# A change to a kernel

A Trainium2 kernel in raw Bass. Each change is traced through the code before it is run; then its result is given, and at the end why.

## The inputs

The reference program's inputs, by name, type and shape:

~~~text
L0_attn_hidden_states: float32 [4, 256, 512]
L0_attn_Wq: float32 [4096, 512]
L0_attn_bq: float32 [4096]
L0_attn_Wk: float32 [1024, 512]
L0_attn_bk: float32 [1024]
L0_attn_Wv: float32 [1024, 512]
L0_attn_bv: float32 [1024]
L0_attn_Wo: float32 [512, 4096]
L0_attn_M: float32 [8, 128, 128]
L0_attn_z: float32 [8, 128]
L0_ffn_W_base: float32 [512, 512]
L0_ffn_b_base: float32 [512]
L0_ffn_W_router: float32 [8, 512]
L0_ffn_A: float32 [8, 16, 512]
L0_ffn_B: float32 [8, 512, 16]
L1_attn_in_proj_w: float32 [18560, 512]
L1_attn_conv_w: float32 [10240, 1, 4]
L1_attn_conv_b: float32 [10240]
L1_attn_dt_bias: float32 [128]
L1_attn_A_log: float32 [128]
L1_attn_D: float32 [128]
L1_attn_norm_w: float32 [8192]
L1_attn_out_proj_w: float32 [512, 8192]
L1_ffn_W_up: float32 [512, 512]
L1_ffn_gate_w: float32 [4, 512]
L1_ffn_expert_bias: float32 [4]
L1_ffn_lora_A: float32 [4, 8, 512]
L1_ffn_lora_B: float32 [4, 512, 8]
~~~

## The kernel

This version passes the check below. Parts that the changes do not touch are left out, as marked.

~~~python
import concourse.bass as bass
import numpy as np
from concourse import mybir
from contextlib import ExitStack
F32 = mybir.dt.float32
F32R = mybir.dt.float32r
ALU = mybir.AluOpType
ACT = mybir.ActivationFunctionType
AX = mybir.AxisListType
P = 128
TOKENS, DIM = 1024, 512
NT = TOKENS // P
# ... lines 13 to 16 left out
AH, AG = 8, 4
DEN_EPS = 1e-6
SH, SP_, SG = 128, 64, 8
GH = SH // SG
UH = GH // 2
CT = UH * SP_ // P
# ... lines 23 to 25 left out
TAPS = 4
# ... lines 27 to 30 left out
STEPS = 2 * NT
ORDER = [14, 10, 11, 15, 12, 13, 16, 17, 6, 0, 1, 7, 2, 3, 4, 5, 8, 9]
LEAD = 8
# ... lines 34 to 36 left out
def taken(nc, sems, name):
    sems.append(nc.alloc_semaphore(name))
    return sems[-1]
def mixer_kernel(nc, x_in, wq, bq, wo, mt, z, ffn0, ffn1, w_in, w_dt, par, dt_bias, a_log, w_out, out):
    sems = []
    with ExitStack() as ctx:
        def sb(name, shape, dt=F32):
            return ctx.enter_context(nc.sbuf_tensor(name, shape, dt))
# ... lines 45 to 48 left out
        bank = ctx.enter_context(nc.psum_tensor("bank", [P, 8, HALF], F32))
        ident = sb("ident", [P, P])
# ... lines 51 to 55 left out
        ssm_norm = Norm(nc, ctx, sems, "pn", x, ident, bank, xn=xdt)
        with ExitStack() as inner:
# ... lines 58 to 62 left out
            front_block(nc, front_sems, x, xh, xl, ident, bank, x_in, wq, bq, wo, mt, z, w, ssm_norm, w_bufs, w_in, w_sems)
        nc.clear_and_free_semaphores(front_sems)
        with ExitStack() as inner:
            ssm_block(nc, inner, sems, cleared, w_sems, ssm_norm, x_saved, ident, bank, x, xh, xl, xdt, w_bufs, w_in, w_dt, par, dt_bias,
                      a_log, w_out, ncs_dram, ecs_dram, units_dram, ffn1, out)
class Norm:
    def __init__(self, nc, ctx, sems, tag, x, ident, bank, xn=None):
        self.x, self.ident, self.bank = x, ident, bank
        def sb(name, shape, dt=F32):
            return ctx.enter_context(nc.sbuf_tensor(f"{tag}_{name}", shape, dt))
        def sem(name):
            return taken(nc, sems, (f"{tag}_{name}"))
        self.xn = sb("xn", [P, 2, DIM]) if xn is None else xn
        self.stats = sb("stats", [P, NT, 6])
        self.mv = sb("mv", [P, NT, 2])
        self.small = sb("small", [P, 6, NT])
        self.var_ready = sem("var_ready")
        self.sd_ready = sem("sd_ready")
        self.xn_ready = sem("xn_ready")
        self.turned = sem("turned")
        self.hi_ready = sem("hi_ready")
        self.lo_ready = sem("lo_ready")
# ... lines 85 to 87 left out
def rsqrt_vector(nc, dve, link, small, sd_ready, waits=1):
    dve.wait_ge(sd_ready, waits)
    link(nc.vector.reciprocal(small[:, 2, :], small[:, 1, :]))
    link(nc.vector.tensor_tensor(small[:, 3, :], small[:, 2, :], small[:, 2, :], ALU.mult))
# ... lines 92 to 97 stand in the diff
def three_pass(nc, out, ah, al, bh, bl, first, last):
    nc.tensor.matmul(out, ah, bh, start=first, stop=False)
    nc.tensor.matmul(out, ah, bl, start=False, stop=False)
    return nc.tensor.matmul(out, al, bh, start=False, stop=last)
def front_block(nc, sems, x, xh, xl, ident, bank, x_in, wq, bq, wo, mt, z, w, next_norm, w_bufs,
                w_in, w_sems):
    with ExitStack() as ctx:
        def sb(name, shape, dt=F32):
            return ctx.enter_context(nc.sbuf_tensor("a_" + name, shape, dt))
        def sem(name):
            return taken(nc, sems, ("a_" + name))
        n = Norm(nc, ctx, sems, "a", x, ident, bank, xn=sb("xn", [P, NT // 2, DIM]))
        en = Norm(nc, ctx, sems, "e0n", x, ident, bank, xn=n.xn)
        HT = NT // 2
# ... lines 112 to 179 left out
        hw_ready = sem("hw_ready")
        hw_turned = sem("hw_turned")
        hwt_hi = sem("hwt_hi")
# ... lines 183 to 188 stand in the diff
        def mo_bank(h):
            return 4 if h == 0 else 3
        def out_bank(h, t):
# ... lines 192 to 202 left out
        with nc.Block() as block:
            @block.sync
            def _(sp):
# ... lines 206 to 221 left out
                sp.sem_inc(in_hi, LEAD)
                sp.sem_inc(in_split, LEAD)
                sp.sem_inc(in_loaded[0], 16)
                sp.sem_inc(in_loaded[1], 16)
# ... lines 226 to 228 left out
            def _(pool):
                nc.gpsimd.memset(ident[:], 1.0).then_inc(zeroed, 1)
# ... lines 231 to 272 left out
                pool.wait_ge(en.xn_ready, HT)
# ... lines 274 to 276 left out
                pool.wait_ge(en.xn_ready, NT)
# ... lines 278 to 285 left out
            def _(act):
# ... lines 287 to 292 left out
                def root(n, hf):
                    tiles = slice(hf * HT, (hf + 1) * HT)
                    act.wait_ge(n.var_ready, hf + 1)
                    nc.scalar.activation(n.small[:, 1, tiles], n.small[:, 0, tiles], ACT.Sqrt).then_inc(n.sd_ready, 1)
                def high(n, t, first):
                    act.wait_ge(n.turned, t + 1)
# ... lines 299 to 309 left out
                def elu_parts(h, hf):
# ... lines 311 to 315 left out
                    nc.scalar.activation(expq[:, cols], q, ACT.Relu, bias=bq_neg[:, h:h + 1],
                                         scale=-1.0).then_inc(act_chain, 1)
                    act.wait_ge(act_chain, n_half)
                    nc.scalar.activation(expq[:, cols], expq[:, cols], ACT.Exp, scale=-1.0)
                    nc.scalar.activation(reluq[:, cols], q, ACT.Relu, bias=bq_sb[:, h:h + 1]).then_inc(q_read, 1)
# ... lines 321 to 352 left out
                def scale_out(t):
# ... lines 354 to 357 left out
                    nc.scalar.activation(scaled_slot(t), bank[:, out_bank(AH - 1, t), :], ACT.Copy,
                                         scale=rden[:, (AH - 1) % 2, t:t + 1]).then_inc(scaled, 1)
# ... lines 360 to 362 left out
                def exponential(hf):
                    tiles = slice(hf * HT, (hf + 1) * HT)
                    act.wait_ge(logits_ready, hf + 1)
                    nc.scalar.activation(sel[:, 0, tiles, :], sel[:, 0, tiles, :], ACT.Exp).then_inc(probs_ready, 1)
# ... lines 367 to 372 stand in the diff
                act.wait_ge(in_hi, LEAD)
                scale_out(4)
                scale_out(5)
                root(en, 0)
                scale_out(6)
                scale_out(7)
                for t in range(HT):
                    high(en, t, turn_bank(t))
# ... lines 381 to 385 left out
                root(en, 1)
                high_of_hw(0)
                high(en, 4, turn_bank(4))
                high(en, 5, turn_bank(5))
                in_high(LEAD, 1)
                in_high(LEAD + 1, 2)
                read_a(4)
                high(en, 6, turn_bank(6))
                read_a(5)
                high(en, 7, turn_bank(7))
# ... lines 396 to 401 stand in the diff
                high(next_norm, 2, next_bank(2))
                high_of_hw(1)
                high(next_norm, 3, next_bank(3))
                nc.scalar.activation(eps[:], ident[:, 0:1], ACT.Sqrt)
            @block.vector
            def _(dve):
                count = [0]
                def link(ins):
                    count[0] += 1
                    ins.then_inc(chain, 1)
                    dve.wait_ge(chain, count[0])
# ... lines 413 to 425 left out
                def scale(n, hf):
                    tiles = slice(hf * HT, (hf + 1) * HT)
                    rsqrt_vector(nc, dve, link, n.small[:, :, tiles], n.sd_ready, hf + 1)
                    link(nc.vector.scalar_tensor_tensor(out=n.small[:, 4, tiles], in0=n.mv[:, tiles, 0], scalar=-1.0,
                                                        in1=n.small[:, 5, tiles], op0=ALU.mult, op1=ALU.mult))
                def normalise(n, t):
                    if t >= HT:
                        dve.wait_ge(n.turned, t - HT + 1)
                    nc.vector.tensor_scalar(n.xn[:, t % HT, :], x[:, t, :], n.small[:, 5, t:t + 1],
                                            n.small[:, 4, t:t + 1], ALU.mult, ALU.add).then_inc(n.xn_ready, 1)
                def low(n, t, first):
                    dve.wait_ge(n.hi_ready, t + 1)
                    cols = slice(t * P, (t + 1) * P)
                    nc.vector.tensor_tensor(xl[:, :, cols], bank[:, first, :].rearrange("p (k c) -> p k c", k=KT),
                                            f(xh[:, :, cols]), ALU.subtract).then_inc(n.lo_ready, 1)
# ... lines 441 to 461 left out
                def add_out(h, t):
                    dve.wait_ge(out_done, h * NT + t + 1)
                    first, den = out_bank(h, t), rden[:, h % 2, t:t + 1]
                    if h >= FUSED:
                        nc.vector.scalar_tensor_tensor(
                            out=x[:, t, :], in0=bank[:, first, :], scalar=den,
                            in1=x[:, t, :], op0=ALU.mult, op1=ALU.add).then_inc(added, 1)
                    else:
                        link(nc.vector.tensor_scalar(den, bank[:, first, ZC + h:ZC + h + 1], DEN_EPS, None, ALU.add))
                        link(nc.vector.reciprocal(den, den))
                        halves = x[:, t, :].rearrange("p (a c) -> p a c", a=2)
                        nc.vector.scalar_tensor_tensor(
                            out=halves, in0=bank[:, first:first + 2, 0:ZC], scalar=den,
                            in1=halves, op0=ALU.mult, op1=ALU.add).then_inc(added, 1)
                for i in range(1, AH + 2):
# ... lines 477 to 491 left out
                    if i <= AH:
                        h = i - 1
                        if h >= FUSED:
# ... lines 495 to 499 left out
                            nc.vector.reciprocal(rden[:, h % 2, :], rden[:, h % 2, :]).then_inc(rden_ready, 1)
# ... lines 501 to 548 left out
                def add_mixed(t):
                    dve.wait_ge(mixed_done, t + 1)
                    dve.wait_ge(biased, t + 1)
# ... lines 552 to 557 stand in the diff
                    nc.vector.tensor_scalar(n.xn[:, t, :], x[:, t, :], next_norm.small[:, 5, t:t + 1],
                                            next_norm.small[:, 4, t:t + 1], ALU.mult, ALU.add).then_inc(next_norm.xn_ready, 1)
                link(last)
                variances(en, 0)
                scale(en, 0)
                for t in range(HT):
                    normalise(en, t)
                for t in range(HT):
                    low(en, t, turn_bank(t))
                for t in range(HT, NT):
                    add_low_part(t - HT)
                    dve.wait_ge(pool_added, t - HT + 1)
                    last = en.statistics(nc, t)
# ... lines 571 to 573 left out
                variances(en, 1)
                scale(en, 1)
                normalise(en, 4)
                normalise(en, 5)
                low_of_hw(0)
                normalise(en, 6)
                normalise(en, 7)
                low(en, 4, turn_bank(4))
                low(en, 5, turn_bank(5))
                add_mixed(0)
                add_mixed(1)
# ... lines 585 to 599 stand in the diff
                low(next_norm, 1, next_bank(1))
                low_of_hw(1)
                low(next_norm, 2, next_bank(2))
                add_mixed(4)
                low(next_norm, 3, next_bank(3))
                for t in range(HT + 1, NT):
                    add_mixed(t)
            @block.tensor
            def _(pe):
                def turn_norm(t):
                    pe.wait_ge(n.xn_ready, t + 1)
                    if t >= HT:
                        pe.wait_ge(n.lo_ready, t - HT + 1)
# ... lines 613 to 615 left out
                    last.then_inc(n.turned, 1)
# ... lines 617 to 652 left out
                for hf in range(2):
                    for t in range(hf * HT, (hf + 1) * HT):
                        turn_norm(t)
                    pe.wait_ge(n.lo_ready, (hf + 1) * HT)
# ... lines 657 to 692 left out
                def turn_again(t):
                    pe.wait_ge(en.xn_ready, t + 1)
                    if t == 0:
                        pe.wait_ge(rden_ready, 2)
# ... lines 697 to 703 stand in the diff
                    last.then_inc(en.turned, 1)
                def products(t):
                    pe.wait_ge(en.lo_ready, t + 1)
# ... lines 707 to 712 left out
                    tok = slice(t * P, (t + 1) * P)
# ... lines 714 to 719 left out
                def base(t):
                    if t == 0:
                        pe.wait_ge(w.w_lo, 3)
                    if t < 2:
                        pe.wait_ge(en.lo_ready, t + 3)
# ... lines 725 to 728 left out
                    tok = slice(t * P, (t + 1) * P)
# ... lines 730 to 732 left out
                def turn_hw(hf):
                    pe.wait_ge(hw_ready, (hf + 1) * HT)
                    pe.wait_ge(a_read, 4 if hf == 0 else 8)
                    for q in range(HT):
                        last = nc.tensor.transpose(bank[0:ER, 3, q * P:(q + 1) * P], hw[:, hf * HT + q, :], ident[:])
                    last.then_inc(hw_turned, 1)
                def low_rank(t):
                    hf, cols = t // HT, slice(t % HT * P, (t % HT + 1) * P)
                    pe.wait_ge(hwt_ready, hf + 1)
# ... lines 742 to 748 stand in the diff
                        pe.wait_ge(a_read, NT - 1)
                    if t == 3:
                        pe.wait_ge(next_norm.lo_ready, 1)
                    for k in range(KT):
# ... lines 753 to 759 stand in the diff
                    products(t)
                base(0)
                base(1)
# ... lines 763 to 786 left out
                pe.wait_ge(next_norm.lo_ready, HT)
                pe.wait_ge(in_split, LEAD + 1)
                project_half(nc, bank, in_h, in_l, xh, xl, LEAD, 0)
class ExpertWeights:
    def __init__(self, nc, ctx, sems, tag, w_base, w_a, w_router, w_b, bias, experts, rank):
        self.nc, self.sources = nc, (w_base, w_a, w_router, w_b, bias)
        self.experts, self.ER = experts, experts * rank
        def sb(name, shape, dt=F32):
            return ctx.enter_context(nc.sbuf_tensor(f"{tag}_{name}", shape, dt))
# ... lines 796 to 799 left out
        self.bias = sb("bias", [P, bias.shape[-1]])
# ... lines 801 to 803 left out
    def load(self, sp):
        w_base, w_a, w_router, w_b, bias = self.sources
# ... lines 806 to 809 left out
        sp.dma_start(self.bias[:], bias.to_broadcast([P, bias.shape[-1]])).then_inc(self.loaded, 16)
# ... lines 811 to 829 left out
        last = three_pass(nc, bank[:, 2 * (j % 2) + hf, :], w_h[:, j % 2, k, :], w_l[:, j % 2, k, :],
                          xh[:, k, cols], xl[:, k, cols], k == 0, k == KT - 1)
    return last
def ssm_block(nc, ctx, sems, cleared, w_sems, n, x_saved, ident, bank, acc, xh, xl, xdt, w_bufs, w_in, w_dt, par, dt_bias, a_log, w_out,
              ncs_dram, ecs_dram, units_dram, ffn, out):
    def sb(name, shape, dt=F32):
        return ctx.enter_context(nc.sbuf_tensor("m_" + name, shape, dt))
    def sem(name):
        return taken(nc, sems, ("m_" + name))
# ... lines 839 to 850 left out
    z_h = sb("z_h", [P, 2, CT, P], F32R)
# ... lines 852 to 858 left out
    z_l = sb("z_l", [P, 2, CT, P], F32R)
    wo_raw = sb("wo_raw", [P, WO_BUFS, DIM])
    wo_h = sb("wo_h", [P, CT, DIM], F32R)
    wo_l = sb("wo_l", [P, CT, DIM], F32R)
# ... lines 863 to 869 left out
    bias = sb("bias", [P, 1])
# ... lines 871 to 899 left out
    xn = wo_raw
    spare = w_raw[:].rearrange("p a k c -> p (a k c)")
# ... lines 902 to 910 left out
    csmall = small_part(6 * NT).rearrange("p (i t) -> p i t", i=6)
# ... lines 912 to 955 left out
    gate_done = sem("gate_done")
# ... lines 957 to 980 left out
    acc_added = sem("acc_added")
# ... lines 982 to 990 left out
    csd_ready = sem("csd_ready")
# ... lines 992 to 997 left out
    xn_ready = sem("xn_ready")
# ... lines 999 to 1027 left out
    def at(g, s):
        return g * STEPS + (s + 1 + STEPS)
# ... lines 1030 to 1035 left out
    def gate_at(g, m):
        return g * GATES + ((m // TILES) * GATES + gate_index[m % TILES] + 1 + GATES)
# ... lines 1038 to 1043 left out
    def behind(kind, s):
        return kind != "lead" and (s >= 0 or kind != "first")
# ... lines 1046 to 1053 left out
    def made_in(kind, s):
        if not own(kind):
            return []
        if not paired(kind, s):
            return [s]
# ... lines 1059 to 1064 stand in the diff
        return g + s // STEPS, s % STEPS
    def has_tile(kind, m):
        return kind != "last" if m >= LEAD else kind != "lead"
# ... lines 1068 to 1080 left out
    LAST = SG - 1
    HT = NT // 2
# ... lines 1083 to 1098 left out
    with nc.Block() as block:
        @block.sync
        def _(sp):
            sp.wait_ge(cleared, 1)
            sp.dma_start(dt_raw, w_dt.rearrange("p k h -> p (k h)")).then_inc(dt_loaded, 16)
            for counted in (clamped, decay_ready, mt_ready, x_turned, xdt_ready, diag_done, y_ready, sq_ready,
                            sq_summed, z_ready, zh_ready, zl_ready, out_done, acc_added):
                sp.sem_inc(counted, STEPS)
            for counted in (xdd_ready, off_done, off_ready):
                sp.sem_inc(counted, STEPS // 2)
            for counted in (first_tap, conv_done, silu_done):
                sp.sem_inc(counted, LEAD_CONVS)
            sp.sem_inc(gate_done, LEAD_GATES)
            sp.sem_inc(proj_done, LEAD)
# ... lines 1113 to 1132 left out
            def load_experts():
                sp.wait_ge(z_ready, at(LAST, NT - 1))
                sp.wait_ge(w_split, tile_at(LAST, LEAD - 1))
# ... lines 1136 to 1138 left out
                for part in range(3):
                    sp.dma_start(b_raw[part * ER:(part + 1) * ER, :], w_b).then_inc(ew_loaded, 16)
                sp.dma_start(bias_sb, e_bias.to_broadcast([P, E_N])).then_inc(ew_loaded, 16)
            def load_residual():
                sp.wait_ge(x_stored, 16)
                sp.wait_ge(z_ready, at(LAST, NT - 1))
# ... lines 1145 to 1147 left out
            sp.dma_start(bias[:], dt_bias).then_inc(bias_loaded, 16)
            sp.dma_start(alog[:], a_log).then_inc(bias_loaded, 16)
            sp.dma_start(par_all[:], par).then_inc(par_loaded, 16)
            sp.dma_start(x_saved, acc[:]).then_inc(x_stored, 16)
# ... lines 1152 to 1174 left out
            def step(g, s, kind):
# ... lines 1176 to 1188 left out
                for m in EARLY[s] + LATE[s]:
                    if has_tile(kind, m) and has_tile(kind, m + 5):
                        sp.wait_ge(w_split, tile_at(g, m + 2))
                        sp.sem_inc(load_begun, 1)
# ... lines 1193 to 1201 left out
            for t in range(NT):
                sp.wait_ge(added, t + 1)
                sp.dma_start(out[t], acc[:, t, :]).then_inc(stored, 16)
            sp.wait_ge(stored, 16 * NT)
        @block.gpsimd
        def _(pool):
# ... lines 1208 to 1214 left out
            def prepare(s):
                if s == STEPS - 1:
                    pool.wait_ge(units_stored, 16)
                    pool.wait_ge(unit_loaded[0], 16)
                    nc.gpsimd.memset(acc[:], 0.0).then_inc(acc_zeroed, 1)
# ... lines 1220 to 1245 left out
            def step(g, s, kind):
# ... lines 1247 to 1258 left out
                if kind == "last" and s == NT:
                    pool.wait_ge(z_ready, at(LAST, NT - 1))
                    pool.wait_ge(w_split, tile_at(LAST, LEAD - 1))
# ... lines 1262 to 1277 left out
            def add_residual(t):
                pool.wait_ge(xs_loaded[0], 16)
                pool.wait_ge(scaled, t - 1)
                nc.gpsimd.tensor_tensor(acc[:, t, :], acc[:, t, :], xs[:, t, :], ALU.add).then_inc(residual_added, 1)
            run(step, prepare)
            pool.wait_ge(xn_ready, HT)
            pool.wait_ge(ew_hi, 4)
            pool.wait_ge(sq_summed, at(LAST, STEPS - 1))
# ... lines 1286 to 1289 left out
        def _(act):
# ... lines 1291 to 1293 left out
            def evict(g, m):
                act.wait_ge(proj_done, tile_at(g, m))
                n = m % TILES
                src, dst = both(m).rearrange("p a c -> p (a c)"), place(m)
                free = NT - 1 if n >= LEAD else -1
                if is_conv[n]:
                    act.wait_ge(conv_par_ready, g + (2 if n >= LEAD else 1))
                    act.wait_ge(z_ready if ORDER[n] < 2 else y_ready, at(g, free))
                    w = conv_par(m)
                    nc.scalar.activation(dst, src, ACT.Identity, bias=par_conv[:, w + TAPS:w + TAPS + 1],
                                         scale=par_conv[:, w + TAPS - 1:w + TAPS]).then_inc(first_tap, 1)
                else:
                    if ORDER[n] in (8, 9):
                        act.wait_ge(cb_last_done, g + m // TILES + 2)
                        act.wait_ge(cb_across_done, g + m // TILES + 2)
                    else:
                        act.wait_ge(z_ready, at(g, free))
                    nc.scalar.activation(dst, src, ACT.Silu).then_inc(gate_done, 1)
# ... lines 1312 to 1314 left out
            def decay(g, s):
# ... lines 1316 to 1319 left out
                for h in range(UH):
                    own_row = unit[:, half, NT * UH + t * UH + h:NT * UH + t * UH + h + 1]
                    last = nc.scalar.activation(mt[:, s % ROW_BUFS, h, :], mt[:, s % ROW_BUFS, h, :], ACT.Relu,
                                                bias=own_row)
# ... lines 1324 to 1326 left out
                nc.scalar.activation(slot, slot, ACT.Exp, scale=-1.0).then_inc(decay_ready, 1)
            def wo_high(g, half, k):
# ... lines 1329 to 1332 left out
                nc.scalar.activation(wo_h[:, k, :], wo_raw[:, k % WO_BUFS, :], ACT.Identity,
                                     scale=par_dn[:, nw:nw + 1]).then_inc(wo_hi, 1)
# ... lines 1335 to 1337 left out
            nc.scalar.activation(n.small[:, 1, tiles], n.small[:, 0, tiles], ACT.Sqrt).then_inc(n.sd_ready, 1)
            act.wait_ge(dt_loaded, 16)
            nc.scalar.activation(dt_h, dt_raw.rearrange("p (k h) -> p k h", k=KT), ACT.Copy).then_inc(dt_hi, 1)
            for t in range(HT, NT):
                act.wait_ge(n.turned, t + 1)
# ... lines 1343 to 1345 left out
            def prepare(s):
                if s == NT:
                    act.wait_ge(bias_loaded, 32)
                    nc.scalar.activation(a_pos[:], alog[:], ACT.Exp).then_inc(a_ready, 1)
                    for hf in range(2):
                        cols = slice(hf * HALF, (hf + 1) * HALF)
                        act.wait_ge(dt_mm, hf + 1)
                        nc.scalar.activation(abs_exp[:, cols], bank[:, 4 + hf, :], ACT.Abs,
                                             bias=bias[:, 0:1]).then_inc(abs_ready, 1)
                        act.wait_ge(abs_ready, hf + 1)
                        nc.scalar.activation(abs_exp[:, cols], abs_exp[:, cols], ACT.Exp, scale=-1.0).then_inc(e_ready, 1)
                        nc.scalar.activation(positive[:, cols], bank[:, 4 + hf, :], ACT.Relu,
                                             bias=bias[:, 0:1]).then_inc(positive_ready, 1)
                if s == 13:
                    act.wait_ge(ncs_ready, 1)
                    v = ncs.rearrange("p (b c s) -> p b c s", b=SEQS, c=CHUNKS)
                    nc.scalar.activation(ecs[:], v[:, :, 1, :], ACT.Exp, scale=-1.0)
                    for b in range(SEQS):
                        last = nc.scalar.activation(end[:, b, :], v[:, b, 0, :], ACT.Exp, bias=neg_last[:, b:b + 1])
                    last.then_inc(exps_ready, 1)
            def square_and_high(g, s):
# ... lines 1367 to 1369 left out
                act.wait_ge(z_ready, at(g, s))
                act.wait_ge(out_done, at(g, s - 2))
                nc.scalar.activation(z_h[:, s % 2, :, :], zg[:], ACT.Copy).then_inc(zh_ready, 1)
# ... lines 1373 to 1379 stand in the diff
                if kind == "lead" and s == NT + 2:
                    act.wait_ge(ratio_ready, 1)
                    nc.scalar.activation(square, abs_exp, ACT.Square).then_inc(square_ready, 1)
                    act.wait_ge(square_ready, 1)
                    nc.scalar.activation(series, square, ACT.Copy, scale=1.0 / 13.0).then_inc(square_ready, 1)
# ... lines 1385 to 1389 left out
                if ahead(kind, s + 2) and not (kind == "lead" and s == STEPS - 1):
# ... lines 1391 to 1398 left out
                if kind == "lead" and s == STEPS - 1:
# ... lines 1400 to 1402 left out
                        square_and_high(g, made)
                for m in EARLY[s]:
# ... lines 1405 to 1410 stand in the diff
                        evict(g, m)
                        w_high(g, m + 2)
# ... lines 1413 to 1415 left out
                for m in LATE[s]:
                    if has_tile(kind, m):
                        silu(g, m)
                if kind == "last" and s == NT + 1:
                    act.wait_ge(ew_loaded, 112)
                    act.wait_ge(proj_done, tile_at(LAST, LEAD - 1))
# ... lines 1422 to 1427 left out
                if kind == "last" and s == STEPS - 2:
                    act.wait_ge(crs_ready, 1)
                    for t in (2, 3):
                        nc.scalar.activation(acc[:, t, :], acc[:, t, :], ACT.Identity,
                                             scale=csmall[:, 5, t:t + 1]).then_inc(scaled, 1)
            def root_of_sums(hf):
                act.wait_ge(cvar_ready, hf + 1)
                tiles = slice(hf * HT, (hf + 1) * HT)
                nc.scalar.activation(csmall[:, 1, tiles], csmall[:, 0, tiles], ACT.Sqrt).then_inc(csd_ready, 1)
            def root_of_variance(hf):
                act.wait_ge(nvar_ready, hf + 1)
                tiles = slice(hf * HT, (hf + 1) * HT)
                nc.scalar.activation(n.small[:, 1, tiles], n.small[:, 0, tiles], ACT.Sqrt).then_inc(nsd_ready, 1)
            def high(t):
                act.wait_ge(y_ready, at(LAST, STEPS - 1))
# ... lines 1443 to 1445 left out
            def normalise_by_act(t):
                act.wait_ge(scale_ready, 1)
                act.wait_ge(xn_turned, t - HT + 1)
                nc.scalar.activation(xn[:, t % HT, :], acc[:, t, :], ACT.Identity, bias=n.small[:, 4, t:t + 1],
                                     scale=n.small[:, 5, t:t + 1]).then_inc(xn_by_act, 1)
# ... lines 1451 to 1458 left out
            def lora_high(hf):
                act.wait_ge(hw_turned, hf + 1)
                act.wait_ge(out_done, at(LAST, STEPS - 1))
# ... lines 1462 to 1483 left out
        def _(dve):
            count = [0]
            def link(ins):
                count[0] += 1
                ins.then_inc(chain, 1)
                dve.wait_ge(chain, count[0])
# ... lines 1490 to 1501 left out
            nc.vector.tensor_scalar(n.small[:, 0, tiles], n.mv[:, tiles, 1], LN_EPS, None, ALU.add).then_inc(n.var_ready, 1)
# ... lines 1503 to 1505 left out
            for t in range(HT, NT):
                nc.vector.tensor_scalar(norm_x(t), acc[:, t, :], n.small[:, 5, t:t + 1], n.small[:, 4, t:t + 1],
                                        ALU.mult, ALU.add).then_inc(n.xn_ready, 1)
            dve.wait_ge(cleared, 1)
            for t in range(HT, NT):
# ... lines 1511 to 1516 left out
                nc.vector.tensor_tensor(xl[:, :, cols], bank[:, norm_bank(t), :].rearrange("p (k c) -> p k c", k=KT),
                                        f(xh[:, :, cols]), ALU.subtract).then_inc(n.lo_ready, 1)
# ... lines 1519 to 1593 left out
                        ins.then_inc(tap_chain, 1)
                        dve.wait_ge(tap_chain, (conv_at(g, m) - LEAD_CONVS - 1) * (TAPS - 2) + back)
                ins.then_inc(conv_done, 1)
# ... lines 1597 to 1603 stand in the diff
                half, t = divmod(s, NT)
                dve.wait_ge(unit_loaded[half], (g + 1) * 16)
                dve.wait_ge(x_turned, at(g, s))
# ... lines 1607 to 1612 left out
            def wo_low(g, half, k):
                dve.wait_ge(wo_hi, wo_at(g, half, k))
                nw = 2 * CT + half * CT + k
                nc.vector.scalar_tensor_tensor(out=wo_l[:, k, :], in0=wo_raw[:, k % WO_BUFS, :],
                                               scalar=par_dn[:, nw:nw + 1], in1=f(wo_h[:, k, :]),
# ... lines 1618 to 1663 left out
            def make_z(g, s):
# ... lines 1665 to 1668 left out
                if t == 0:
                    dve.wait_ge(gate_done, gate_at(g, half * LEAD - 1))
                nc.vector.tensor_tensor(zg[:], y[:], gate[:, half, :, t * P:(t + 1) * P],
                                        ALU.mult).then_inc(z_ready, 1)
            def step(g, s, kind):
                half, t = divmod(s, NT)
                if behind(kind, s - 2):
# ... lines 1676 to 1681 stand in the diff
                    dve.wait_ge(w_split, tile_at(LAST, LEAD - 1))
                    for ct in range(CT):
                        nc.vector.tensor_scalar(d_mat[:, ct, :], ident[:], par_dn[:, CT + ct:CT + ct + 1], None,
                                                ALU.mult).then_inc(d_ready, 1)
                    nc.vector.tensor_tensor(stacked, ident[0:2 * AE, 0:AE], ident[0:2 * AE, AE:2 * AE],
# ... lines 1687 to 1723 left out
                if kind == "lead" and s == STEPS - 1:
                    times_dt(g, s + 1)
                if ahead(kind, s + 2):
                    mask(g, s + 2)
                if made_last(kind, s):
                    make_y(g, s)
# ... lines 1730 to 1736 stand in the diff
                    prepare_late(s)
                for m in LATE[s]:
                    if has_tile(kind, m):
                        taps(g, m)
            def variance_of_sums(hf):
                tiles = slice(hf * HT, (hf + 1) * HT)
                dve.wait_ge(ssum_done, hf + 1)
                dve.wait_ge(w_split, tile_at(LAST, LEAD - 1))
                nc.vector.tensor_scalar(csmall[:, 0, tiles], bank[:, 3, tiles], 1.0 / INTER, SSM_EPS,
# ... lines 1746 to 1752 stand in the diff
                    dve.wait_ge(residual_added, t - 1)
                else:
                    dve.wait_ge(combined, t + 1 if t < 2 else t - 1)
                return n.statistics(nc, t)
            def variance(hf, last):
                link(last)
                for t in range(hf * HT, (hf + 1) * HT):
                    last = nc.vector.bn_aggr(n.mv[:, t, :], n.stats[:, t, :])
                link(last)
                tiles = slice(hf * HT, (hf + 1) * HT)
                nc.vector.tensor_scalar(n.small[:, 0, tiles], n.mv[:, tiles, 1], LN_EPS, None,
                                        ALU.add).then_inc(nvar_ready, 1)
            def variance_to_scale(hf):
                tiles = slice(hf * HT, (hf + 1) * HT)
# ... lines 1767 to 1769 left out
            def normalise(t):
                if t >= HT:
                    dve.wait_ge(xn_turned, t - HT + 1)
                nc.vector.tensor_scalar(xn[:, t % HT, :], acc[:, t, :], n.small[:, 5, t:t + 1], n.small[:, 4, t:t + 1],
                                        ALU.mult, ALU.add).then_inc(xn_ready, 1)
# ... lines 1775 to 1778 left out
            def combine(t):
                dve.wait_ge(xs_loaded[t // HT], 16)
                dve.wait_ge(acc_added, at(LAST, NT + t))
                nc.vector.scalar_tensor_tensor(out=acc[:, t, :], in0=acc[:, t, :], scalar=csmall[:, 5, t:t + 1],
                                               in1=xs[:, t, :], op0=ALU.mult, op1=ALU.add).then_inc(combined, 1)
# ... lines 1784 to 1807 left out
            def lora_low(hf):
                dve.wait_ge(hwt_hi, hf + 1)
                middle = slice(ER, 2 * ER)
                nc.vector.tensor_tensor(hwt[middle, hf, :], bank[middle, hf, :], f(hwt[middle, hf, :]),
                                        ALU.subtract).then_inc(hwt_ready, 1)
            def add_experts(t):
# ... lines 1814 to 1823 stand in the diff
            for t in range(HT):
                normalise(t)
            add_out(LAST, STEPS - 1)
# ... lines 1827 to 1832 left out
            combine(4)
            combine(5)
            combine(6)
            combine(7)
# ... lines 1837 to 1841 left out
            dve.sem_inc(scale_ready, 1)
# ... lines 1843 to 1858 left out
        def _(pe):
            def project(g, m, hf):
                if hf == 0:
# ... lines 1862 to 1865 left out
                    else:
                        pe.wait_ge(gate_done, gate_at(g, before))
# ... lines 1868 to 1900 left out
            def across(g, s, kind):
# ... lines 1902 to 1904 left out
                if paired(kind, s):
                    pe.wait_ge(acc_added, at(g, s - 2))
                else:
                    pe.wait_ge(y_ready, at(g, NT - 1))
                for ct in range(CT):
                    last = nc.tensor.matmul(bank[:, across_bank(kind, s), ct * P:(ct + 1) * P], xdd[:, ct * P:(ct + 1) * P],
                                            cb_across[:, s % NT // CHUNKS, :], start=True, stop=True)
                last.then_inc(off_done, 1)
            def add_up(g, s):
# ... lines 1914 to 1930 stand in the diff
                cols = slice(hf * HALF, (hf + 1) * HALF)
                for k in range(KT):
# ... lines 1933 to 1935 left out
            pe.wait_ge(n.lo_ready, HT)
            pe.wait_ge(w_split, tile_at(-1, LEAD + 1))
            project_half(nc, bank, w_h, w_l, xh, xl, LEAD + 1, 0)
            pe.wait_ge(cleared, 1)
            for t in range(HT, NT):
                pe.wait_ge(n.xn_ready, t + 1)
                for k in range(KT):
                    last = nc.tensor.transpose(bank[:, norm_bank(t), k * P:(k + 1) * P],
                                               norm_x(t)[:, k * P:(k + 1) * P], ident[:])
                last.then_inc(n.turned, 1)
            pe.wait_ge(dt_split, 1)
            dt_half(0).then_inc(dt_mm, 1)
            def prepare(s):
                if s == NT:
                    pe.wait_ge(n.lo_ready, NT)
# ... lines 1951 to 1975 left out
            def step(g, s, kind):
# ... lines 1977 to 2005 left out
                    add_up(g, s - 1)
                if kind == "last" and s == STEPS - 4:
# ... lines 2008 to 2013 stand in the diff
                pe.wait_ge(sq_summed, at(LAST, NT + (hf + 1) * HT - 1))
                pe.wait_ge(gate_done, gate_at(LAST, LEAD - 1))
# ... lines 2016 to 2019 left out
            def turn_norm(t):
                if t < HT + 2:
                    pe.wait_ge(xn_ready, t + 1)
                else:
                    pe.wait_ge(xn_by_act, t - HT - 1)
                if t == 2:
                    pe.wait_ge(y_ready, at(LAST, STEPS - 1))
                if t == 3:
                    pe.wait_ge(off_ready, pair(LAST, STEPS - 1))
# ... lines 2029 to 2058 left out
            def base(t, ks=range(KT)):
# ... lines 2060 to 2063 left out
                if t == 1:
                    pe.wait_ge(acc_added, at(LAST, STEPS - 1))
# ... lines 2066 to 2120 left out
    tiles = w[:INTER * 2 + 2 * SG * P].reshape(-1, P, KT, P).transpose(0, 3, 2, 1)
# ... lines 2122 to 2158 left out
~~~

## The check

Each version is built for the chip and then run in the instruction-level simulator with its race detector on. The run must end, and the outputs must be finite and agree with the reference within bounds. A version can fail by a data race, a semaphore race, a deadlock, NaN or inf, wrong values, a read of memory that it has not written, or a refusal by the build. The simulator fills memory that was never written with NaN and refuses most reads of bytes that still belong to an earlier tile.

## Change 1, to the kernel above

~~~diff
--- before.py
+++ after.py
@@ -92,6 +92,14 @@
     link(nc.vector.tensor_tensor(small[:, 4, :], small[:, 3, :], small[:, 0, :], ALU.mult))
     link(nc.vector.tensor_scalar(small[:, 3, :], small[:, 4, :], -0.5, 1.5, ALU.mult, ALU.add))
     link(nc.vector.tensor_tensor(small[:, 5, :], small[:, 2, :], small[:, 3, :], ALU.mult))
+def rsqrt_through_bank(nc, dve, link, small, part, sd_ready, waits):
+    dve.wait_ge(sd_ready, waits)
+    nc.vector.reciprocal(small[:, 2, :], small[:, 1, :])
+    link(nc.vector.reciprocal(part[:, 0, :], small[:, 1, :]))
+    link(nc.vector.tensor_tensor(part[:, 1, :], part[:, 0, :], small[:, 2, :], ALU.mult))
+    link(nc.vector.tensor_tensor(part[:, 2, :], part[:, 1, :], small[:, 0, :], ALU.mult))
+    link(nc.vector.tensor_scalar(part[:, 1, :], part[:, 2, :], -0.5, 1.5, ALU.mult, ALU.add))
+    link(nc.vector.tensor_tensor(small[:, 5, :], part[:, 1, :], small[:, 2, :], ALU.mult))
 def turn_idle(nc, bank, ident, count, spare=7):
     for _ in range(count):
         nc.tensor.transpose(bank[:, spare, 0:P], ident[:], ident[:])
@@ -183,6 +191,8 @@
         hwt_ready = sem("hwt_ready")
         mixed_done = sem("mixed_done")
         mixed = sem("mixed")
+        next_scale = sem("next_scale")
+        next_by_act = sem("next_by_act")
         FUSED = AH - 2
         def q_bank(i, hf):
             return 2 * i + hf if i < 2 else (2 * (i - 2) + hf) % 3
@@ -367,6 +377,11 @@
                 def high_of_hw(hf):
                     act.wait_ge(hw_turned, hf + 1)
                     nc.scalar.activation(hwt_h[:, hf, :], bank[0:ER, 3, :], ACT.Copy).then_inc(hwt_hi, 1)
+                def normalise_by_act(t):
+                    act.wait_ge(next_scale, 1)
+                    act.wait_ge(en.turned, NT)
+                    nc.scalar.activation(n.xn[:, t, :], x[:, t, :], ACT.Identity, bias=next_norm.small[:, 4, t:t + 1],
+                                         scale=next_norm.small[:, 5, t:t + 1]).then_inc(next_by_act, 1)
                 def in_high(m, loads):
                     act.wait_ge(in_loaded[m % W_BUFS], 16 * loads)
                     nc.scalar.activation(in_h[:, m % 2, :, :], in_raw[:, m % W_BUFS, :, :], ACT.Copy).then_inc(in_hi, 1)
@@ -396,6 +411,8 @@
                 read_a(6)
                 root(next_norm, 0)
                 read_a(7)
+                normalise_by_act(2)
+                normalise_by_act(3)
                 exponential(1)
                 high(next_norm, 0, next_bank(0))
                 high(next_norm, 1, next_bank(1))
@@ -552,6 +569,14 @@
                     nc.vector.tensor_tensor(x[:, t, :], x[:, t, :], bank[:, 4 + t % 4, :], ALU.add).then_inc(mixed, 1)
                     dve.wait_ge(mixed, t + 1)
                     return next_norm.statistics(nc, t)
+                def scale_next():
+                    tiles = slice(0, HT)
+                    part = bank[:, 0, 0:3 * HT].rearrange("p (i t) -> p i t", i=3)
+                    rsqrt_through_bank(nc, dve, link, next_norm.small[:, :, tiles], part, next_norm.sd_ready, 1)
+                    link(nc.vector.scalar_tensor_tensor(
+                        out=next_norm.small[:, 4, tiles], in0=next_norm.mv[:, tiles, 0], scalar=-1.0,
+                        in1=next_norm.small[:, 5, tiles], op0=ALU.mult, op1=ALU.mult))
+                    dve.sem_inc(next_scale, 1)
                 def normalise_next(t):
                     if t == 0:
                         dve.wait_ge(en.turned, NT)
@@ -585,15 +610,15 @@
                 add_mixed(2)
                 add_low_part(4)
                 low(en, 6, turn_bank(6))
-                last = add_mixed(3)
                 add_low_part(5)
                 low(en, 7, turn_bank(7))
-                link(last)
+                link(add_mixed(3))
                 add_low_part(6)
                 variances(next_norm, 0)
-                scale(next_norm, 0)
-                for t in range(HT):
-                    normalise_next(t)
+                scale_next()
+                normalise_next(0)
+                normalise_next(1)
+                dve.sem_inc(next_norm.xn_ready, 2)
                 add_low_part(7)
                 choose(1)
                 low(next_norm, 0, next_bank(0))
@@ -697,7 +722,7 @@
                     if t in (2, 3):
                         pe.wait_ge(scaled, t - 1)
                     if t >= HT:
-                        pe.wait_ge(en.lo_ready, 2 if t == 4 else t if t >= 6 else 1)
+                        pe.wait_ge(en.lo_ready, 2 if t == 4 else t - 1 if t >= 6 else 1)
                     for k in range(KT):
                         last = nc.tensor.transpose(bank[:, turn_bank(t), k * P:(k + 1) * P],
                                                    en.xn[:, t % HT, k * P:(k + 1) * P], ident[:])
@@ -742,7 +767,10 @@
                     three_pass(nc, bank[:, 4 + t % 4, :], hwt_h[:, hf, cols], hwt_l[:, hf, cols],
                                b_h[:], b_l[:], False, True).then_inc(mixed_done, 1)
                 def turn_next(t):
-                    pe.wait_ge(next_norm.xn_ready, t + 1)
+                    if t < 2:
+                        pe.wait_ge(next_norm.xn_ready, t + 1)
+                    else:
+                        pe.wait_ge(next_by_act, t - 1)
                     if t < 2:
                         pe.wait_ge(en.lo_ready, NT - t)
                     if t == 2:
@@ -753,7 +781,7 @@
                         last = nc.tensor.transpose(bank[:, next_bank(t), k * P:(k + 1) * P],
                                                    n.xn[:, t, k * P:(k + 1) * P], ident[:])
                     last.then_inc(next_norm.turned, 1)
-                turn_idle(nc, bank, ident, 12, spare=3)
+                turn_idle(nc, bank, ident, 26, spare=3)
                 for t in range(HT):
                     turn_again(t)
                 for t in range(HT):
@@ -1059,6 +1087,8 @@
         return [s - 1] if behind(kind, s - 1) else []
     def made_last(kind, s):
         return kind == "last" and s == NT - 1
+    def sum_bank(g, s):
+        return 2 if g == LAST and s == STEPS - 1 else 7
     def across_bank(kind, s):
         return 7 if paired(kind, s) else 5
     def normal(g, s):
@@ -1373,7 +1403,7 @@
             def step(g, s, kind):
                 half, t = divmod(s, NT)
                 for m in EARLY[s]:
-                    if has_tile(kind, m):
+                    if has_tile(kind, m) and not (kind == "last" and s == NT):
                         evict(g, m)
                         if has_tile(kind, m + 2):
                             w_high(g, m + 2)
@@ -1405,6 +1435,7 @@
                     if has_tile(kind, m) and is_conv[m % TILES]:
                         silu(g, m)
                 if made_last(kind, s):
+                    evict(g, LEAD - 1)
                     square_and_high(g, s)
                 for m in LATE[s]:
                     if has_tile(kind, m):
@@ -1597,7 +1628,7 @@
             def add_out(g, s):
                 dve.wait_ge(out_done, at(g, s))
                 dve.wait_ge(acc_zeroed, 1)
-                nc.vector.tensor_tensor(acc[:, s % NT, :], acc[:, s % NT, :], bank[:, 7, :],
+                nc.vector.tensor_tensor(acc[:, s % NT, :], acc[:, s % NT, :], bank[:, sum_bank(g, s), :],
                                         ALU.add).then_inc(acc_added, 1)
             def times_dt(g, s):
                 g, s = g + s // STEPS, s % STEPS
@@ -1676,6 +1707,9 @@
                     add_out(g, s - 2)
                 if kind == "last" and s == STEPS - 3:
                     variance_of_sums(0)
+                if kind == "last" and s == STEPS - 1:
+                    combine(0)
+                    combine(1)
                 if s == NT and kind in ("first", "middle"):
                     copy_conv_par(g + 1)
                 if s == NT - 1 and kind == "last":
@@ -1730,7 +1764,6 @@
                     make_z(g, s)
                 if kind == "last" and s == STEPS - 2:
                     sums_to_scale(0)
-                    combine(0)
                 if s == STEPS - 1 and kind in ("first", "middle"):
                     times_dt(g, s + 1)
                 if kind == "lead":
@@ -1746,7 +1779,12 @@
                                         ALU.mult, ALU.add).then_inc(cvar_ready, 1)
             def sums_to_scale(hf):
                 tiles = slice(hf * HT, (hf + 1) * HT)
-                rsqrt_vector(nc, dve, link, csmall[:, :, tiles], csd_ready, hf + 1)
+                if hf == 0:
+                    part = bank[:, 0, 0:3 * HT].rearrange("p (i t) -> p i t", i=3)
+                    dve.wait_ge(gate_done, gate_at(LAST, LEAD - 1))
+                    rsqrt_through_bank(nc, dve, link, csmall[:, :, tiles], part, csd_ready, 1)
+                else:
+                    rsqrt_vector(nc, dve, link, csmall[:, :, tiles], csd_ready, 2)
                 dve.sem_inc(crs_ready, 1)
             def statistics(t):
                 if t in (2, 3):
@@ -1814,10 +1852,9 @@
                 dve.wait_ge(lora_done, t + 1)
                 nc.vector.tensor_tensor(acc[:, t, :], acc[:, t, :], bank[:, base_bank(t), :], ALU.add).then_inc(added, 1)
             run(step, prepare)
-            add_out(LAST, STEPS - 2)
-            combine(1)
             statistics(0)
             statistics(1)
+            add_out(LAST, STEPS - 2)
             statistics(2)
             variance(0, statistics(3))
             variance_to_scale(0)
@@ -1914,17 +1951,17 @@
                 g, s = g + s // STEPS, s % STEPS
                 half, t = divmod(s, NT)
                 pe.wait_ge(zh_ready, at(g, s))
-                pe.wait_ge(acc_added, at(g, s - 1))
+                pe.wait_ge(acc_added, at(g, s - (2 if g == LAST and s == STEPS - 1 else 1)))
                 if s % 2 == 0 and not (g == LAST and s >= NT):
                     pe.wait_ge(off_ready, pair(g, s + 1))
                 for ct in range(CT):
                     if t == 0:
                         pe.wait_ge(wo_split, wo_at(g, half, ct))
-                    nc.tensor.matmul(bank[:, 7, :], z_h[:, s % 2, ct, :], wo_h[:, ct, :], start=ct == 0, stop=False)
-                    nc.tensor.matmul(bank[:, 7, :], z_h[:, s % 2, ct, :], wo_l[:, ct, :], start=False, stop=False)
+                    nc.tensor.matmul(bank[:, sum_bank(g, s), :], z_h[:, s % 2, ct, :], wo_h[:, ct, :], start=ct == 0, stop=False)
+                    nc.tensor.matmul(bank[:, sum_bank(g, s), :], z_h[:, s % 2, ct, :], wo_l[:, ct, :], start=False, stop=False)
                 pe.wait_ge(zl_ready, at(g, s))
                 for ct in range(CT):
-                    last = nc.tensor.matmul(bank[:, 7, :], z_l[:, s % 2, ct, :], wo_h[:, ct, :], start=False,
+                    last = nc.tensor.matmul(bank[:, sum_bank(g, s), :], z_l[:, s % 2, ct, :], wo_h[:, ct, :], start=False,
                                             stop=ct == CT - 1)
                 last.then_inc(out_done, 1)
             def dt_half(hf):
@@ -2008,6 +2045,8 @@
                     sums(0)
                 if s != STEPS - 1:
                     for m in todo[1:]:
+                        if kind == "lead" and m == LEAD + 6:
+                            turn_idle(nc, bank, ident, 20)
                         project(g, m, 0)
                         project(g, m, 1)
             def sums(hf):
~~~

### Trace

1. Hunks in order.
- `rsqrt_through_bank`: a new helper on the vector queue; `part` holds three PSUM rows.
- Front semaphores `next_scale` and `next_by_act`.
- `normalise_by_act(t)` on ScalarE: reads `x[:, t]` and `next_norm.small` rows 4 and 5, writes `n.xn[:, t]`. Called for t = 2, 3 after `read_a(7)`.
- `scale_next()`: `part` = bank 0, columns 0 to 11, then `sem_inc(next_scale, 1)`.
- Vector order: `add_mixed(3)` moves after `low(en, 7, ...)`; only tiles 0 and 1 use `normalise_next`, followed by `dve.sem_inc(next_norm.xn_ready, 2)`.
- `turn_again`: for t = 6, 7 the `en.lo_ready` count goes from 6, 7 to 5, 6.
- `turn_next`: t = 0, 1 wait on `xn_ready`, t = 2, 3 on `next_by_act`. `turn_idle` on bank 3 grows from 12 to 26.
- `sum_bank`: bank 2 for the very last output sum, bank 7 otherwise; used in `add_out` and `add_up`.
- `evict(g, LEAD - 1)` of the last group moves from step 8 to step 7 on ScalarE.
- `combine(0)` and `combine(1)` move into step 15; `sums_to_scale(0)` uses bank 0; the tail's `add_out(LAST, STEPS - 2)` moves after two statistics.
- `add_up` waits on `acc_added` one count lower for the last sum; 20 idle transposes are added in the lead group.

2. Arithmetic of the helper. Old: row 3 = r·r, row 4 = row 3·v, row 3 = -0.5·row 4 + 1.5, row 5 = r·row 3. New: part 0 = r, part 1 = r·r, part 2 = part 1·v, part 1 = -0.5·part 2 + 1.5, row 5 = part 1·r. The values agree. Each instruction has at most one PSUM tensor input, and every PSUM write is fp32, as the Trainium skill's PSUM page requires. The operands are legal.

3. Its first reciprocal has no increment. Is `small[:, 2, :]` read early by `tensor_tensor(part[:, 1, :], part[:, 0, :], small[:, 2, :], ...)`? Between them stands `link(nc.vector.reciprocal(part[:, 0, :], ...))`, whose completion is awaited. The skill calls VectorE a strict FIFO and says one intervening vector instruction plus a semaphore removes the stale read. That closes it.

4. ScalarE's new normalise. `normalise_by_act(2)` needs `next_scale` = 1. The `sem_inc` for it comes after a `link(...)` on the row 4 write, so rows 4 and 5 are complete. `x[:, 2]` and `x[:, 3]` were finished by `dve.wait_ge(mixed, t + 1)` before the statistics. Slots 2 and 3 of `n.xn` were last read by `turn_again(6)` and `(7)`, covered by `en.turned` NT. Each completion increments `next_by_act`; `turn_next(2)` waits 1 and `turn_next(3)` waits 2. Closed.

5. Can ScalarE block there for ever? `scale_next` needs `sd_ready` = 1 from `root(next_norm, 0)`, issued earlier. `root` needs `var_ready` from `variances(next_norm, 0)`, which follows `add_low_part(6)` and `add_mixed(3)`. `read_a(7)` precedes the normalise. `add_low_part(7)`, `choose(1)` and `exponential(1)` come later on both sides. No cycle is visible.

6. The count of `next_norm.xn_ready`. Previously four `normalise_next` calls gave four completion increments. Now two calls give two, and this line supplies the rest:
`dve.sem_inc(next_norm.xn_ready, 2)`.
The total of 4 is needed by `ssm_block`, where `pe.wait_ge(n.xn_ready, t + 1)` starts at t = 4 with target 5. The total is right.

7. Are the individual waits right too? The vector queue issues:
- `normalise_next(0)`: waits `en.turned` NT, then `tensor_scalar(n.xn[:, 0, :]).then_inc(xn_ready, 1)`;
- `normalise_next(1)`: no wait printed, `tensor_scalar(n.xn[:, 1, :]).then_inc(xn_ready, 1)`;
- `sem_inc(xn_ready, 2)`: no wait between it and the two instructions above.
PE runs `pe.wait_ge(next_norm.xn_ready, 1)` for t = 0 and `>= 2` for t = 1, then transposes `n.xn[:, 0]` and `n.xn[:, 1]`.
The skill's PSUM page says a sequencer-only semaphore instruction waits only for prior instructions to be dispatched, not completed. The standalone increment can therefore fire with both `tensor_scalar` instructions in flight. The value goes 0 to 2, and both PE waits pass with neither tile written.

8. Does another PE wait cover those writes? `turn_next(0)` also waits `en.lo_ready` 8, and `low(en, 7, ...)` is earlier on the vector queue than `normalise_next(0)`. `turn_next(1)` waits `en.lo_ready` 7, earlier still. The first wait for `next_by_act` belongs to t = 2, after both transposes are issued, and depends only on `next_scale`. None of these proves that tile 0 or tile 1 is complete. The other printed vector `sem_inc` lines in this diff differ: `next_scale` and `crs_ready` stand behind a `link` wait and feed semaphores with no competing increment. In the front block's sync stream, the early `in_hi` increments are held apart by `act.wait_ge(in_hi, LEAD)`. Nothing of the sort separates the new one. The waits for 1 and 2 can be met by different increments, so this is a semaphore race.

9. Loosened `turn_again` counts. `turn_again(6)` now needs five lows, that is `low(en, 4)`; `turn_again(7)` needs `low(en, 5)`. This is right if `turn_bank(t)` equals `turn_bank(t - 2)` for t = 6, 7. The definition of `turn_bank` is left out, so the question stays open.

10. Bank 0 in `scale_next`. The vector engine has read out `en` tiles 6 and 7 before it, and `turn_next(0)` was meant to follow `normalise_next(0)`. Other PE users at that point stand in left-out lines. With the fault of step 7 the transpose could start after `scale_next`'s links anyway, so bank 0 adds no visible fault. The 26 idle transposes keep the position and bank 3 of the former 12.

11. Final sum in bank 2. `project` uses banks 2·(j % 2) + hf, so tile 7 fills banks 2 and 3. ScalarE's `evict(g, 7)` is that tile's reader and ends in an increment; `sums(0)` on PE waits `gate_done` at LEAD - 1 before `add_up` of step 15. Bank 2 is then free. `add_up(15)` waits `acc_added` at 13, since sum 14 sits in bank 7, and `add_out(LAST, STEPS - 1)` reads bank 2 after `out_done` at 15. Closed as far as printed.

12. Moved `evict`. It waits `proj_done` for tile 7, projected on PE; the exact step of that projection is left out. For the last group `has_tile` is false for m >= 8, so no `w_high(g, 9)` is dropped. No visible cycle.

13. Moved combines. `statistics(0)` and `(1)` wait `combined` 1 and 2, both now issued in step 15, before the tail. `combine(0)` and `(1)` need `acc_added` at NT and NT + 1, long past. `sums_to_scale(0)` waits `gate_done` before writing bank 0, so the projection readers that end in a gate are covered. `add_out(LAST, 14)` still precedes `add_out(LAST, 15)`. Closed.

14. Weighing. The `xn_ready` increment follows from printed lines and does not depend on a hidden definition: two waits of PE can be met by a standalone increment instead of the completions they stand for. Its consequence, an early read of `n.xn`, is the same fault seen as data. The loosened `turn_again` waits are only possible faults. The forecast is a semaphore race on `next_norm.xn_ready`.

Verdict before the run: it fails with a semaphore race (chance of passing: 27 in 100).

### Result

The version failed with a semaphore race.

~~~text
SemaphoreRace: PE (I-2272) waits for semaphore $102 pn_xn_ready >= 1, which can be met by DVE (I-1179) (incremented it to 1) and also by DVE (I-1181) (incremented it to 4): on hardware the wait may pass after either.
~~~

## Trying a fix

Step 7 found this fault. The message's pn_xn_ready is next_norm.xn_ready; its wait >= 1 can be met by DVE I-1179, the increment to 1, or by I-1181, the standalone increment to 4. The latter must be ordered behind both normalise_next completions.

~~~diff
--- before.py
+++ after.py
@@ -619,4 +619,5 @@
                 normalise_next(0)
                 normalise_next(1)
+                dve.wait_ge(next_norm.xn_ready, 2)
                 dve.sem_inc(next_norm.xn_ready, 2)
                 add_low_part(7)
~~~

The vector queue now adds its 2 only after both tensor_scalar completions, so the increments counted by PE's waits for 1 and 2 come first, and the total stays 4. The new wait depends only on earlier vector instructions and adds no cycle. The remaining risk is a second fault hidden by this one: the loosened turn_again counts or the new uses of banks 0 and 2, whose left-out lines cannot be checked. A pass is likelier than not. Chance of passing: 77 in 100.

The patched version passed the check.

The run confirms that the patched version passes the check; it was not run on a chip. The added wait cures the fault: the bare increment keeps its amount and place, and its order is now enforced. The vector queue now waits for both writes before `add_low_part(7)`. The text before the run is too strict where it says that the bare increment "must be ordered behind both normalise_next completions": an order after PE's waits for 1 and 2 would be safe as well. Passing does not prove the change's other hunks one by one; the forecast's doubt about left-out lines remains open.

## Why change 1 failed

The deciding rule is in the Trainium skill's PSUM page: a sequencer-only instruction waits only for dispatch of earlier instructions, while an engine-attached increment fires on completion. By that page a chip can be harmed too: the transposes could read old data in `n.xn` (not run). Before the change, four completion increments and no bare one here protected the same PE waits.

The trace in hindsight. The forecast was right and so was its cause. Step 7 decided it, with step 8 ruling out the other PE waits.

Step 3 is false in "one intervening vector instruction plus a semaphore removes the stale read": by the skill's VectorE page, the semaphore or one intervening vector instruction each remove it. The step's conclusion stands. Step 8 is false in saying that the first `next_by_act` wait "depends only on `next_scale`": `normalise_by_act` also waits for `en.turned` NT. That wait says nothing of tiles 0 and 1 of the new normalise, so the conclusion of step 8 stands too.

Step 9 rested on the left-out `turn_bank`, step 11 on the left-out body of `project`, and step 12 on an unseen projection step. The patched version keeps those changes, so none of these doubts made it fail in the simulator; the chip is not settled by that. The trace named no certain second fault.

To carry over. When a change puts a standalone `sem_inc` on a semaphore that also takes completion increments, check each wait for a lower count that does not count it. If the bare increment can meet that wait instead of an increment which the wait counts, it must be ordered after the increments which that wait counts, for example by a wait on the issuing queue as here, or after that wait itself.
